# A change to a kernel

A Trainium2 kernel in raw Bass. Each change is traced through the code before it is run; then its result is given, and at the end why.

## The inputs

The reference program's inputs, by name, type and shape:

~~~text
L0_attn_hidden_states: float32 [4, 2048, 256]
L0_attn_in_proj_w: float32 [1024, 256]
L0_attn_conv_w: float32 [512, 4]
L0_attn_conv_b: float32 [512]
L0_attn_x_proj_w: float32 [96, 512]
L0_attn_dt_proj_w: float32 [512, 64]
L0_attn_dt_proj_b: float32 [512]
L0_attn_A_log: float32 [512, 16]
L0_attn_D_param: float32 [512]
L0_attn_out_proj_w: float32 [256, 512]
L0_ffn_wqkv: float32 [2, 256, 1536]
L0_ffn_q_scale: float32 [2, 64]
L0_ffn_k_scale: float32 [2, 64]
L0_ffn_wo: float32 [2, 512, 256]
L0_ffn_ln_g: float32 [2, 256]
L0_ffn_ln_b: float32 [2, 256]
L0_ffn_w1: float32 [2, 256, 1364]
L0_ffn_b1: float32 [2, 1364]
L0_ffn_w2: float32 [2, 682, 256]
L0_ffn_b2: float32 [2, 256]
L1_attn_Wq: float32 [256, 256]
L1_attn_bq: float32 [256]
L1_attn_Wk: float32 [256, 256]
L1_attn_bk: float32 [256]
L1_attn_Wv: float32 [256, 256]
L1_attn_bv: float32 [256]
L1_attn_gamma: float32 [256]
L1_attn_beta: float32 [256]
L1_ffn_gate_w: float32 [64, 256]
L1_ffn_gate_b: float32 [64]
L1_ffn_w1: float32 [64, 176, 256]
L1_ffn_w2: float32 [64, 256, 176]
L1_ffn_w3: float32 [64, 176, 256]
L1_ffn_ws1: float32 [352, 256]
L1_ffn_ws2: float32 [256, 352]
L1_ffn_ws3: float32 [352, 256]
~~~

## The kernel

This version passes the check below. Parts that the changes do not touch are left out, as marked.

~~~python
from contextlib import ExitStack
import numpy as np
import concourse.bass as bass
from concourse import mybir
from concourse.alu_op_type import AluOpType as ALU
F32 = mybir.dt.float32
BF16 = mybir.dt.bfloat16
I32 = mybir.dt.int32
ACT = mybir.ActivationFunctionType
AX = mybir.AxisListType
P = 128
B, L, D = 4, 2048, 256
T = B * L
NT = T // P
WPB = L // P
CH = 512
CT = CH // P
NC = T // CH
DH = D // P
# ... lines 20 to 23 left out
HID = int(D * 4 * 2 / 3)
NJ = -(-HID // P)
# ... lines 26 to 30 left out
SLOTS = 70
NS = 5
DI, NST, WC, R = 512, 16, 4, 64
Q = DI // P
CPB = L // CH
# ... lines 36 to 46 left out
BJ = -(-HID // NJ)
# ... lines 48 to 54 left out
def program(nc, A, out, book):
# ... lines 56 to 65 left out
    def rows(stage, slot, n, shift=0):
        at = (stage * SLOTS + slot) * P + shift
        return xs[at:at + n, :]
    with ExitStack() as top:
        def const(name, shape, dt=F32):
            return top.enter_context(nc.sbuf_tensor(name, shape, dt))
        ident = const("ident", [P, P])
# ... lines 73 to 77 left out
        with nc.cleanup_on_exit(), ExitStack() as ctx:
            mamba(nc, ctx, A, rows, x_in, ssm_out, ident, mhalf)
        for l in range(NL):
            with nc.cleanup_on_exit(), ExitStack() as ctx:
                attention(nc, ctx, A, rows, tabs, l, ident, identb, mhalf, xb_d)
            with nc.cleanup_on_exit(), ExitStack() as ctx:
                gated(nc, ctx, A, rows, l, ident, mhalf)
        with nc.cleanup_on_exit(), ExitStack() as ctx:
            route(nc, ctx, A, rows, x_in, ssm_out, xb_d, x1_d, xn1_d, y_d, kv_d, ident, mhalf, zrow)
        with nc.cleanup_on_exit(), ExitStack() as ctx:
            experts(nc, ctx, A, xb_d, y_d, ident)
        with nc.cleanup_on_exit(), ExitStack() as ctx:
            final(nc, ctx, A, x1_d, xn1_d, y_d, kv_d, out_rows, ident, mhalf)
def allocators(nc, ctx, tag=""):
    def sb(name, shape, dt=F32):
        return ctx.enter_context(nc.sbuf_tensor(name + tag, shape, dt))
    def ps(name, cols):
        return ctx.enter_context(nc.psum_tensor(name + tag, [P, cols], F32))
    def sem(name):
        return nc.alloc_semaphore(name + tag)
    return sb, ps, sem
def setup(nc, ctx, A, rows, tabs, ident, identb, mhalf, zrow):
    sb, ps, sem = allocators(nc, ctx)
# ... lines 101 to 104 left out
        sem(n) for n in ("id0", "zrow", "tab_load", "ltab", "zeros", "tabs"))
    s_id1 = sem("id1")
    with nc.Block() as block:
        @block.gpsimd
        def _(pool):
            pool.memset(zrow[:], 0.0).then_inc(s_zrow, 1)
            pool.memset(mhalf[:], -0.5)
            pool.memset(ident[:], 0.0)
            pool.memset(identb[:], 0.0).then_inc(s_id0, 1)
            pool.wait_ge(s_id0, 1)
            for m in (ident, identb):
# ... lines 116 to 118 left out
        def _(dve):
            dve.wait_ge(s_load, 16 * (1 + 6 * NL))
            for l in range(NL):
                dve.tensor_tensor(out=ltab[:, l], in0=base[:], in1=fac[:, l:l + 1, :].to_broadcast([P, WPB, 4 * DK]),
                                  op=ALU.mult).then_inc(s_ltab, 1)
        @block.sync
        def _(sp):
            sp.dma_start(base[:], A["c_rotary"].rearrange("w p c -> p w c")).then_inc(s_load, 16)
            for l in range(NL):
                for q, nm in enumerate(("L0_ffn_q_scale", "L0_ffn_k_scale")):
                    s = A[nm][l:l + 1, :]
                    o = 2 * q * DK
                    for dst, src in ((o, s), (o + DK, s[:, HK:DK]), (o + DK + HK, s[:, 0:HK])):
                        n = src.shape[1]
                        sp.dma_start(fac[:, l, dst:dst + n], src.to_broadcast([P, n])).then_inc(s_load, 16)
            sp.wait_ge(s_zrow, 1)
            for s in range(NS - 1):
                for b in range(B):
                    sp.dma_start(rows(s, tile_slot(b * WPB), 1, -1), zrow[0:1, :]).then_inc(s_zeros, 16)
            for l in range(NL):
                sp.wait_ge(s_ltab, l + 1)
                sp.dma_start(tabs[l * L:(l + 1) * L, :].rearrange("(w p) c -> p w c", p=P),
                             ltab[:, l]).then_inc(s_tabs, 16)
            sp.wait_ge(s_zeros, 16 * (NS - 1) * B)
# ... lines 143 to 158 stand in the diff
    xT = sb("mxT", [P, DH, CH])
# ... lines 160 to 200 stand in the diff
                ins.then_inc(done, 1)
            def in_x(f, q):
                if q < 2:
# ... lines 204 to 307 stand in the diff
        def _(act):
            def turn(f):
                act.wait_ge(s_tr, f + 1)
                for h in range(DH):
                    ins = act.activation(xT[:, h], p_f[h][:], ACT.Copy)
                ins.then_inc(s_xT, 1)
            def in_x(f, q):
                if q == 0:
                    act.wait_ge(s_carry, f + 1)
                act.wait_ge(s_inx, 4 * f + q + 1)
# ... lines 318 to 354 stand in the diff
                act.wait_ge(s_ea, f + 1)
                act.activation(ee[:], ee[:], ACT.Ln, bias=one[:]).then_inc(s_ln, 1)
            def front(f, n):
# ... lines 358 to 400 stand in the diff
                act.wait_ge(s_op, 2 * e + half + 1)
                act.activation(so[:, 2 * half:2 * half + 2].rearrange("p j d -> p (j d)"), p_f[half][:],
                               ACT.Copy).then_inc(s_so, 1)
# ... lines 404 to 423 stand in the diff
        def _(dve):
            def norm_a(c):
                dve.wait_ge(s_x, 16 * (c + 1))
                for j in range(CT):
                    ins = dve.bn_stats(nst[:, j], xin[:, j])
                ins.then_inc(s_nst, 1)
                dve.wait_ge(s_nst, c + 1)
                for j in range(CT):
                    ins = dve.bn_aggr(nmv[:, j], nst[:, j])
                ins.then_inc(s_nmv, 1)
                dve.wait_ge(s_nmv, c + 1)
                dve.tensor_scalar(nrs[:], nmv[:, :, 1], 1e-5, None, ALU.add).then_inc(s_nva, 1)
            def norm_b(c):
                dve.wait_ge(s_nrs, c + 1)
                for j in range(CT):
                    ins = dve.tensor_scalar(xin[:, j], xin[:, j], nmv[:, j, 0:1], nrs[:, j:j + 1], ALU.subtract,
                                            ALU.mult)
                ins.then_inc(s_nrm, 1)
# ... lines 442 to 577 stand in the diff
                if c > 0:
                    sp.wait_ge(s_tr, c)
                    sp.wait_ge(s_sxn, 16 * c)
                sp.dma_start(xin[:], tiles(x_in[c * CH:(c + 1) * CH, :])).then_inc(s_x, 16)
            def store_xn(c):
                sp.wait_ge(s_nrm, c + 1)
                sp.dma_start(tiles(rows(0, chunk_slot(c), CH)), xin[:]).then_inc(s_sxn, 16)
# ... lines 585 to 618 stand in the diff
    wo = sb("wo", [P, INNER // P, D])
    hx = [sb(f"hx{k}", [P, D]) for k in range(2)]
    tab = [sb(f"tab{k}", [P, 4, DK]) for k in range(2)]
    msk = [sb(f"msk{k}", [P, 2 * P], BF16) for k in range(2)]
    res = [sb(f"res{k}", [P, D]) for k in range(2)]
    xo = [sb(f"xo{k}", [P, D]) for k in range(2)]
    hT = sb("hT", [P, DH, P])
    sq = sb("sq", [P, 2 * INNER])
    n2 = [sb(f"n2{k}", [P, 2 * H]) for k in range(2)]
    rn = [sb(f"rn{k}", [P, 2 * H]) for k in range(2)]
# ... lines 629 to 637 left out
    p_qk, p_v, p_s, p_t, p_o = (ps(n, w) for n, w in (
# ... lines 639 to 642 left out
    s_w, s_none, s_zeros, s_zeroed = (sem(n) for n in ("a_weights", "a_none", "a_zeros", "a_zeroed"))
# ... lines 644 to 659 left out
    with nc.Block() as block:
        @block.tensor
        def _(pe):
            def turn_in(f):
# ... lines 664 to 666 left out
                for c in range(DH):
                    ins = pe.transpose(p_v[:, c * P:(c + 1) * P], hx[f % 2][:, c * P:(c + 1) * P], ident[:])
# ... lines 669 to 691 left out
            def scores(t, half):
# ... lines 693 to 706 left out
                for a in range(2):
                    for w, there in enumerate((qkT[(t - 1) % RING], here)):
                        for g in range(2):
                            c = (2 * half + a) * P
                            at = ((2 * g + a) * 2 + w) * P
# ... lines 712 to 745 left out
            def project(t):
                pe.wait_ge(s_oTe, t + 1)
                for c in range(INNER // P):
                    ins = pe.matmul(p_o[:, 0:D], oT[:, c * P:(c + 1) * P], wo[:, c, :], start=(c == 0),
                                    stop=(c == INNER // P - 1))
                ins.then_inc(s_wo, 1)
# ... lines 752 to 778 left out
        def _(act):
            def turn_out(t):
# ... lines 781 to 783 left out
                act.activation(oT[:], p_o[:], ACT.Copy).then_inc(s_oTe, 1)
            def turn_in(f):
# ... lines 786 to 788 left out
                act.activation(hT[:].rearrange("p c t -> p (c t)"), p_v[:, 0:D], ACT.Copy).then_inc(s_hTe, 1)
# ... lines 790 to 803 left out
            def turn_prob(t, half):
# ... lines 805 to 809 left out
                act.activation(tf[:, 0:INNER], p_t[:, 0:INNER], ACT.Copy).then_inc(s_pa[half], 1)
            def turn_qk(f):
# ... lines 812 to 814 left out
                act.activation(qkT[f % RING][:], p_qk[:], ACT.Copy).then_inc(s_qkTe, 1)
# ... lines 816 to 820 left out
            def values(f):
# ... lines 822 to 824 left out
                act.activation(vv[f % RING][:], p_v[:], ACT.Copy).then_inc(s_ve, 1)
# ... lines 826 to 852 left out
        def _(dve):
            def divide(t):
# ... lines 855 to 860 left out
                dve.tensor_tensor(out=o_sb[:].rearrange("p (h c) -> p h c", h=H),
                                  in0=p_o[:].rearrange("p (h c) -> p h c", h=H),
                                  in1=rden[:].unsqueeze(2).to_broadcast([P, H, DK]), op=ALU.mult).then_inc(s_o, 1)
# ... lines 864 to 876 left out
            def residual(t):
# ... lines 878 to 881 left out
                dve.tensor_tensor(out=xo[t % 2][:], in0=p_o[:, 0:D], in1=res[t % 2][:], op=ALU.add).then_inc(s_xo, 1)
# ... lines 883 to 889 left out
            def rotate(f):
# ... lines 891 to 907 left out
                dve.tensor_reduce(n2[k][:], sq[:].rearrange("p (h c) -> p h c", c=DK), AX.X, ALU.add).then_inc(s_n2, 1)
# ... lines 909 to 946 left out
        def _(sp):
            def load_tile(f):
# ... lines 949 to 955 left out
                at = (l * WPB + f % WPB) * P
# ... lines 957 to 985 left out
def gated(nc, ctx, A, rows, l, ident, mhalf):
    sb, ps, sem = allocators(nc, ctx, f"_{l}")
    w1 = sb("w1", [P, DH, 2 * HID])
    w2 = sb("w2", [BJ, NJ, D])
    b1 = sb("b1", [BJ, 2, NJ])
    b2 = sb("b2", [P, D])
# ... lines 992 to 995 left out
    st, mv, rstd = sb("gst", [P, CT, 6]), sb("gmv", [P, CT, 2]), sb("grstd", [P, CT])
# ... lines 997 to 1001 left out
    s_w = sem("g_weights")
    s_h, s_r, s_out = ([sem(f"g_{n}{k}") for k in range(2)] for n in ("h", "r", "out"))
    s_tr, s_w1, s_w2, s_gelu = (sem("g_" + n) for n in ("tr", "w1", "w2", "gelu"))
    s_st, s_mv, s_var, s_rs, s_norm, s_hT, s_hid, s_y, s_rb = (
        sem("g_" + n) for n in ("st", "mv", "var", "rs", "norm", "hT", "hid", "y", "rb"))
    with nc.Block() as block:
        @block.sync
        def _(sp):
# ... lines 1010 to 1017 left out
            for j in range(NJ):
                n = BLK[j]
                sp.dma_start(w2[0:n, j, :], A["L0_ffn_w2"][l, j * BJ:j * BJ + n, :]).then_inc(s_w, 16)
                for q in range(2):
                    at = q * HID + j * BJ
# ... lines 1023 to 1092 left out
        def _(dve):
# ... lines 1094 to 1119 left out
            def gate(c, j):
                n, k = BLK[j], j % 2
                if j == 0 and c > 0:
                    dve.wait_ge(s_w2, 2 * c)
                dve.wait_ge(s_gelu, NJ * c + j + 1)
                dve.scalar_tensor_tensor(out=hid[0:n, j], in0=p_a[k][0:n, :], scalar=b1[0:n, 0, j:j + 1],
                                         in1=gg[k][0:n, :], op0=ALU.add, op1=ALU.mult).then_inc(s_hid, 1)
# ... lines 1127 to 1161 left out
def route(nc, ctx, A, rows, x_in, ssm_out, xb_d, x1_d, xn1_d, y_d, kv_d, ident, mhalf, zrow):
    sb, ps, sem = allocators(nc, ctx)
    x, s0, f0 = sb("rx", [P, CT, D]), sb("rs0", [P, CT, D]), sb("rf0", [P, CT, D])
    st, mv, rs = sb("rst", [P, CT, 6]), sb("rmv", [P, CT, 2]), sb("rrs", [P, CT])
    xe = [sb(f"xe{k}", [P, CT, EXT]) for k in range(2)]
    xT = sb("rxT", [P, DH, CH])
# ... lines 1168 to 1171 left out
    cs = sb("rcs", [P, CT, 2, D])
# ... lines 1173 to 1199 left out
    p_h = [ps(f"rp_h{k}", CH) for k in range(2)]
    lg = p_l[:, 0:CT * NE].rearrange("p (j e) -> p j e", j=CT)
    s_w, s_x, s_cs, s_sx1, s_sz, s_kvo, s_y0 = (
        sem("r_" + n) for n in ("weights", "x", "cs", "sx1", "sz", "kvo", "y0"))
    s_sxn, s_disp = ([sem(f"r_{n}{k}") for k in range(2)] for n in ("sxn", "disp"))
    s_tr, s_kp, s_ksum, s_kvsum, s_lg, s_pos, s_sp, s_z = (
        sem("r_" + n) for n in ("tr", "kp", "ksum", "kvsum", "lg", "pos", "sp", "z"))
    s_sf, s_xT, s_kg, s_vg, s_lex, s_sg, s_zs = (sem("r_" + n) for n in ("sf", "xT", "kg", "vg", "lex", "sg", "zs"))
    s_sm, s_x1, s_st, s_mv, s_va, s_ln, s_ka, s_krs, s_kvst, s_lmx, s_lsub = (
        sem("r_" + n) for n in ("sm", "x1", "st", "mv", "va", "ln", "ka", "krs", "kvst", "lmx", "lsub"))
    s_lsum, s_lrec, s_sc, s_sb, s_m8, s_m6, s_mr, s_mkf, s_mb, s_ms, s_ma = (
        sem("r_" + n) for n in ("lsum", "lrec", "sc", "sb", "m8", "m6", "mr", "mkf", "mb", "ms", "ma"))
    s_sl, s_sw, s_s8, s_so, s_idx, s_tk, s_tw, s_sh = (
# ... lines 1213 to 1571 left out
def experts(nc, ctx, A, xb_d, y_d, ident):
    sb, ps, sem = allocators(nc, ctx)
    EB, U, AHEAD = EI // 2, 8, 4
# ... lines 1575 to 1577 left out
    xT = [sb(f"exT{k}", [P, DH, P]) for k in range(2)]
# ... lines 1579 to 1583 left out
    s_x, s_w, s_add = ([sem(f"e_{n}{k}") for k in range(U)] for n in ("x", "w", "add"))
    s_tr, s_up, s_dn, s_xT, s_sg, s_far, s_idx, s_hd, s_yb = (
# ... lines 1586 to 1682 left out
def final(nc, ctx, A, x1_d, xn1_d, y_d, kv_d, out_rows, ident, mhalf):
    sb, ps, sem = allocators(nc, ctx)
    xn, x1, ym = ([sb(f"{n}{k}", [P, CT, D]) for k in range(CPB)] for n in ("fxn", "fx1", "fym"))
    cs = [sb(f"fcs{k}", [P, CT, 2, D]) for k in range(2)]
    kv = sb("fkv", [P, 2 * D])
    xT = sb("fxT", [P, DH, CH])
# ... lines 1689 to 1698 left out
    st, mv, rs = sb("fst", [P, CT, 6]), sb("fmv", [P, CT, 2]), sb("frs", [P, CT])
    p_tr, p_q, p_t2, p_o = (ps(n, CT * D) for n in ("fp_tr", "fp_q", "fp_t2", "fp_o"))
    s_w, s_kv, s_ones = (sem("f_" + n) for n in ("weights", "kv", "ones"))
    s_xn, s_x1, s_ym = ([sem(f"f_{n}{k}") for k in range(CPB)] for n in ("xn", "x1", "ym"))
    s_cs, s_out = ([sem(f"f_{n}{k}") for k in range(2)] for n in ("cs", "out"))
    s_tr, s_qp, s_t2, s_o, s_xT, s_qg, s_qrT, s_sy = (
        sem("f_" + n) for n in ("tr", "qp", "t2", "o", "xT", "qg", "qrT", "sy"))
    s_qa, s_qrs, s_zz, s_ze, s_rz, s_os, s_re, s_st, s_mv, s_va, s_ln, s_ga, s_be, s_sy1 = (
        sem("f_" + n) for n in ("qa", "qrs", "zz", "ze", "rz", "os", "re", "st", "mv", "va", "ln", "ga", "be", "sy1"))
    s_qr, s_zt, s_rs, s_fin = (sem("f_" + n) for n in ("qr", "zt", "rs", "fin"))
    with nc.Block() as block:
# ... lines 1710 to 1742 left out
        def _(pe):
            def queries(f):
# ... lines 1745 to 1755 left out
                for j in range(CT):
                    dst = p_q[:, j * D:(j + 1) * D]
# ... lines 1758 to 1901 left out
    half = np.arange(0, DK, 2, dtype=np.float32)
# ... lines 1903 to 1907 left out
    scale = base[None, :] ** ((t - L // 2) / np.float32(P // 2)).astype(np.float32)[:, None]
    scale = np.concatenate([scale, scale], axis=-1)
# ... lines 1910 to 1917 left out
    sel = np.broadcast_to((np.arange(96)[:, None] % 32 == np.arange(32)[None, :])[:, :, None], (96, 32, P))
# ... lines 1919 to 1936 left out
        A = {k: nc.dram_tensor(f"in_{k}", v.shape, mybir.dt.from_np(v.dtype), kind="ExternalInput").ap()
             for k, v in arrays.items()}
# ... lines 1939 to 1942 left out
~~~

## The check

Each version is built for the chip and then run in the instruction-level simulator with its race detector on. The run must end, and the outputs must be finite and agree with the reference within bounds. A version can fail by a data race, a semaphore race, a deadlock, NaN or inf, wrong values, a read of memory that it has not written, or a refusal by the build. The simulator fills memory that was never written with NaN and refuses most reads of bytes that still belong to an earlier tile.

## Change 1, to the kernel above

~~~diff
--- before.py
+++ after.py
@@ -143,16 +143,20 @@
             sp.wait_ge(s_tabs, 16 * NL)
 def mamba(nc, ctx, A, rows, x_in, ssm_out, ident, mhalf):
     sb, ps, sem = allocators(nc, ctx)
-    NB, LAG = 4, 2
+    NG, BANKS, STEPS = 4, 4, Q * 4
+    TILES = STEPS * 4
+    dl_d = nc.dram_tensor("delta_rows", [2, DI, CH], F32).ap()
+    du_d = nc.dram_tensor("drive_rows", [2, DI, CH], F32).ap()
+    bc_d = nc.dram_tensor("bc_rows", [2, 2 * NST, CH], F32).ap()
     w_in = sb("w_in", [P, DH, 2 * DI])
     w_xp = sb("w_xp", [P, Q, R + 2 * NST])
-    w_bc = sb("w_bc", [P, Q, 3, 2 * NST])
     w_dt = sb("w_dt", [R, DI])
     w_out = sb("w_out", [P, Q, D])
     cw = sb("cw", [P, Q, WC])
     cb, dtb, dpar = (sb(n, [P, Q]) for n in ("cb", "dtb", "dpar"))
-    am = sb("am", [P, Q, NST])
-    sel = sb("sel", [96, 2 * NST, P], BF16)
+    am = sb("am", [P, Q, 4, NG])
+    skipw = sb("skipw", [P, Q, P])
+    fold = sb("fold", [P, 32])
     one = sb("one", [P, 1])
     xin = sb("xin", [P, CT, D])
     nst, nmv, nrs = sb("nst", [P, CT, 6]), sb("nmv", [P, CT, 2]), sb("nrs", [P, CT])
@@ -160,41 +164,43 @@
     xr = sb("xr", [P, Q, WC - 1 + CH])
     cv = sb("cv", [P, Q, CH])
     xd = sb("xd", [R, CH])
-    bc, bcr = sb("bc", [96, CH]), sb("bcr", [96, CH])
-    bct = sb("bct", [96, CH], BF16)
-    bc3 = [sb(f"bc3{k}", [96, CH], BF16) for k in range(2)]
-    ee = sb("ee", [P, Q, CH])
-    uu, sz, dl, du, da = ([sb(f"{n}{k}", [P, Q, CH]) for k in range(2)] for n in ("uu", "sz", "dl", "du", "da"))
-    hh = [sb(f"hh{k}", [P, Q, CH]) for k in range(NB)]
-    cs = [sb(f"cs{k}", [P, CH]) for k in range(NB)]
-    hlast = sb("hlast", [P, NST, Q])
+    bcs = sb("bcs", [96, CH])
+    ee, dl, du = (sb(n, [P, Q, CH]) for n in ("ee", "dl", "du"))
+    uu, sz = ([sb(f"{n}{k}", [P, Q, CH]) for k in range(2)] for n in ("uu", "sz"))
+    brep, crep = ([sb(f"{n}{k}", [P, NG, CH]) for k in range(2)] for n in ("brep", "crep"))
+    dlrep, durep = ([sb(f"{n}{k}", [P, 4, CH]) for k in range(2)] for n in ("dlrep", "durep"))
+    db, hh = ([sb(f"{n}{k}", [P, 4, CH]) for k in range(2)] for n in ("db", "hh"))
+    hlast = sb("hlast", [P, TILES])
     so = sb("so", [P, CT, D])
-    p_acc = ps("p_acc", Q * CH)
-    p_b, p_c = ps("p_b", CH), ps("p_c", CH)
+    p_h = ps("p_h", BANKS * CH)
+    p_acc, p_cv = ps("p_acc", CH), ps("p_cv", CH)
     p_f = [ps(f"p_f{k}", CH) for k in range(2)]
-    s_w, s_x, s_sxn, s_st = (sem(n) for n in ("m_weights", "m_x", "m_sxn", "m_st"))
-    s_one, s_aexp, s_nst, s_nmv, s_nva, s_nrs, s_nrm = (
-        sem("m_" + n) for n in ("one", "aexp", "nst", "nmv", "nva", "nrs", "nrm"))
-    s_aneg = sem("m_aneg")
-    s_tr, s_inx, s_inz, s_xp, s_bc, s_dt, s_bn, s_cn, s_ac, s_op = (
-        sem("m_" + n) for n in ("tr", "inx", "inz", "xp", "bc", "dt", "bn", "cn", "ac", "op"))
-    s_xT, s_xr, s_zr, s_u, s_xd, s_bcs, s_rl, s_ea, s_ln, s_sz, s_ex, s_ce, s_so = (
-        sem("m_" + n) for n in ("xT", "xr", "zr", "u", "xd", "bcs", "rl", "ea", "ln", "sz", "ex", "ce", "so"))
-    s_carry, s_tap, s_b1, s_r1, s_b2, s_r2, s_b3c, s_sp, s_du, s_db, s_sc, s_yu = (
-        sem("m_" + n) for n in ("carry", "tap", "b1", "r1", "b2", "r2", "b3c", "sp", "du", "db", "sc", "yu"))
-    s_hl, s_hc, s_yz = (sem("m_" + n) for n in ("hl", "hc", "yz"))
+    s_w, s_x, s_sxn, s_st, s_dw, s_bw = (sem("m_" + n) for n in ("weights", "x", "sxn", "st", "dw", "bw"))
+    s_rep, s_bcr = ([sem(f"m_{n}{k}") for k in range(2)] for n in ("rep", "bcr"))
+    s_one, s_aexp, s_aneg, s_skipw, s_fold = (sem("m_" + n) for n in ("one", "aexp", "aneg", "skipw", "fold"))
+    s_nst, s_nmv, s_nva, s_nrs, s_nrm = (sem("m_" + n) for n in ("nst", "nmv", "nva", "nrs", "nrm"))
+    s_tr, s_inx, s_inz, s_xp, s_dt, s_ac, s_op = (sem("m_" + n) for n in ("tr", "inx", "inz", "xp", "dt", "ac", "op"))
+    s_xT, s_xr, s_zr, s_u, s_sz, s_xd, s_rl, s_ea, s_ln, s_hl, s_ex, s_so = (
+        sem("m_" + n) for n in ("xT", "xr", "zr", "u", "sz", "xd", "rl", "ea", "ln", "hl", "ex", "so"))
+    s_carry, s_tap, s_cv, s_sc, s_hc, s_yz = (sem("m_" + n) for n in ("carry", "tap", "cv", "sc", "hc", "yz"))
+    s_sp, s_du, s_db = (sem("m_" + n) for n in ("sp", "du", "db"))
+    def kept(i):
+        b, at = i // (CPB * TILES), i % (CPB * TILES)
+        return b * (CPB - 1) * TILES + at + 1
     with nc.Block() as block:
         @block.tensor
         def _(pe):
             def turn(f):
+                if f > 0:
+                    pe.wait_ge(s_rl, 4 * f)
+                if f > 2:
+                    pe.wait_ge(s_so, 2 * (f - 2))
                 pe.wait_ge(s_nrm, f + 1)
-                if f > 0:
-                    pe.wait_ge(s_zr, 4 * f)
                 for h in range(DH):
                     for j in range(CT):
                         ins = pe.transpose(p_f[h][:, j * P:(j + 1) * P], xin[:, j, h * P:(h + 1) * P], ident[:])
                 ins.then_inc(s_tr, 1)
-            def project(f, q, o, done):
+            def project(q, o, done):
                 for h in range(DH):
                     ins = pe.matmul(p_f[q % 2][:], w_in[:, h, o + q * P:o + (q + 1) * P], xT[:, h], start=(h == 0),
                                     stop=(h == DH - 1))
@@ -204,104 +210,78 @@
                     pe.wait_ge(s_xT, f + 1)
                 else:
                     pe.wait_ge(s_xr, 4 * f + q - 1)
-                project(f, q, 0, s_inx)
+                project(q, 0, s_inx)
             def in_z(f, q):
                 if q < 2:
                     pe.wait_ge(s_xr, 4 * f + q + 3)
-                    if f > 1:
-                        pe.wait_ge(s_so, 2 * (f - 2) + q + 1)
                 else:
-                    pe.wait_ge(s_rl, 4 * f + q + 1)
-                project(f, q, DI, s_inz)
+                    pe.wait_ge(s_zr, 4 * f + q - 1)
+                project(q, DI, s_inz)
             def x_proj(f, k):
-                pe.wait_ge(s_zr, 4 * f + 2)
+                if f > 1:
+                    pe.wait_ge(s_so, 2 * (f - 2) + 2)
                 pe.wait_ge(s_u, f + 1)
                 for q in range(Q):
-                    ins = pe.matmul(p_f[0][0:R, :], w_xp[:, q, 0:R], uu[k][:, q], start=(q == 0), stop=(q == Q - 1))
+                    ins = pe.matmul(p_f[0][0:96, :], w_xp[:, q, :], uu[k][:, q], start=(q == 0), stop=(q == Q - 1))
                 ins.then_inc(s_xp, 1)
-            def bc_proj(f, k):
-                for q in range(Q):
-                    ins = pe.matmul(p_f[1][0:96, :], w_bc[:, q].rearrange("p r n -> p (r n)"), uu[k][:, q],
-                                    start=(q == 0), stop=(q == Q - 1))
-                ins.then_inc(s_bc, 1)
             def dt_proj(f, q):
-                if q == 0:
-                    pe.wait_ge(s_xd, f + 1)
-                elif q == 1:
-                    pe.wait_ge(s_bcs, f + 1)
-                else:
+                pe.wait_ge(s_xd, f + 1)
+                if q >= 2:
                     pe.wait_ge(s_rl, 4 * f + q - 1)
-                pe.matmul(p_f[q % 2][:], w_dt[:, q * P:(q + 1) * P], xd[:], start=True, stop=True).then_inc(s_dt, 1)
+                pe.matmul(p_f[(q + 1) % 2][:], w_dt[:, q * P:(q + 1) * P], xd[:], start=True, stop=True).then_inc(s_dt, 1)
             def front(f, n):
                 k = f % 2
                 if n == 0:
                     turn(f)
-                elif n in (1, 2):
-                    in_x(f, 2 * n - 2)
-                    in_x(f, 2 * n - 1)
-                elif n == 5:
+                    in_x(f, 0)
+                    in_x(f, 1)
+                elif n == 1:
+                    in_x(f, 2)
+                    in_x(f, 3)
                     in_z(f, 0)
                     in_z(f, 1)
+                elif n == 2:
+                    in_z(f, 2)
+                    in_z(f, 3)
+                elif n == 7:
+                    x_proj(f, k)
                 elif n == 8:
-                    x_proj(f, k)
-                elif n == 9:
-                    bc_proj(f, k)
-                elif n in (10, 11):
-                    dt_proj(f, 2 * n - 20)
-                    dt_proj(f, 2 * n - 19)
-                elif n in (12, 13):
-                    in_z(f, n - 10)
-            def cast(c, n):
-                g = c * NST + n
-                if n == 0:
-                    pe.wait_ge(s_b3c, c + 1)
-                if g > 0:
-                    pe.wait_ge(s_db, g)
-                pe.matmul(p_b[:], sel[:, n, :], bc3[c % 2][:], start=True, stop=True).then_inc(s_bn, 1)
-                if g > 0:
-                    pe.wait_ge(s_ce, g)
-                pe.matmul(p_c[:], sel[:, NST + n, :], bc3[c % 2][:], start=True, stop=True).then_inc(s_cn, 1)
-            def add_state(c, n):
-                g = c * NST + n
-                if n == 0 and c > 0:
-                    pe.wait_ge(s_yu, c)
-                pe.wait_ge(s_hc, g + 1)
-                for q in range(Q):
-                    ins = pe.matmul(p_acc[:, q * CH:(q + 1) * CH], ident[:], hh[g % NB][:, q], start=(n == 0),
-                                    stop=(n == NST - 1), skip_group_check=True)
+                    for q in range(Q):
+                        dt_proj(f, q)
+            def add_states(c, q, g):
+                s = (c * Q + q) * NG + g
+                if g == 0:
+                    if s > 0:
+                        pe.wait_ge(s_yz, c * Q + q)
+                    pe.matmul(p_acc[:], skipw[:, q], uu[c % 2][:, q], start=True, stop=False, skip_group_check=True)
+                pe.wait_ge(s_hc, 4 * s + 4)
+                for j in range(4):
+                    ins = pe.matmul(p_acc[32 * j:32 * j + 32, :], fold[:], hh[s % 2][:, j], start=False,
+                                    stop=(g == NG - 1), skip_group_check=True)
                 ins.then_inc(s_ac, 1)
             def out_proj(e, half):
-                k = e % 2
-                pe.wait_ge(s_yz, e + 1)
+                pe.wait_ge(s_yz, 4 * e + 4)
                 if e + 2 < NC:
-                    pe.wait_ge(s_xr, 4 * (e + 2) + 4)
-                else:
-                    pe.wait_ge(s_zr, 4 * NC)
-                if e + 1 == NC:
+                    pe.wait_ge(s_zr, 4 * (e + 2) + 4)
+                elif e + 1 == NC:
                     pe.wait_ge(s_so, 2 * e)
                 for j in (2 * half, 2 * half + 1):
                     for q in range(Q):
-                        ins = pe.matmul(p_f[half][:, (j % 2) * D:(j % 2 + 1) * D], uu[k][:, q, j * P:(j + 1) * P],
+                        ins = pe.matmul(p_f[half][:, (j % 2) * D:(j % 2 + 1) * D], uu[e % 2][:, q, j * P:(j + 1) * P],
                                         w_out[:, q, :], start=(q == 0), stop=(q == Q - 1))
                 ins.then_inc(s_op, 1)
             pe.wait_ge(s_w, 16 * WLOADS)
-            for n in range(NST):
+            for n in range(STEPS):
                 front(0, n)
+            pe.wait_ge(s_skipw, 1)
+            pe.wait_ge(s_fold, 1)
             for c in range(NC):
-                cast(c, 0)
-                for n in range(NST):
-                    if n + 1 < NST:
-                        cast(c, n + 1)
-                    if n >= LAG:
-                        add_state(c, n - LAG)
-                    elif c > 0:
-                        add_state(c - 1, n - LAG + NST)
-                    if n in (3, 4) and c > 0:
-                        out_proj(c - 1, n - 3)
+                for n in range(STEPS):
                     if c + 1 < NC:
                         front(c + 1, n)
-            for n in range(NST - LAG, NST):
-                add_state(NC - 1, n)
+                    if n in (4, 5) and c > 0:
+                        out_proj(c - 1, n - 4)
+                    add_states(c, n // NG, n % NG)
             out_proj(NC - 1, 0)
             out_proj(NC - 1, 1)
         @block.scalar
@@ -318,37 +298,32 @@
                 act.activation(xr[:, q, WC - 1:], p_f[q % 2][:], ACT.Copy).then_inc(s_xr, 1)
             def in_z(f, q, k):
                 if q == 0 and f > 1:
-                    act.wait_ge(s_yz, f - 1)
+                    act.wait_ge(s_yz, 4 * (f - 1))
                 act.wait_ge(s_inz, 4 * f + q + 1)
                 act.activation(sz[k][:, q], p_f[q % 2][:], ACT.Copy).then_inc(s_zr, 1)
-            def silu_u(f, k):
+            def silus(f, k):
                 if f > 1:
                     act.wait_ge(s_op, 2 * (f - 1))
-                act.wait_ge(s_tap, 4 * f + 4)
+                act.wait_ge(s_cv, 4 * f + 4)
                 for q in range(Q):
                     ins = act.activation(uu[k][:, q], cv[:, q], ACT.Silu, bias=cb[:, q:q + 1])
                 ins.then_inc(s_u, 1)
-            def silu_z(f, k):
                 act.wait_ge(s_zr, 4 * f + 4)
                 act.activation(sz[k][:], sz[k][:], ACT.Silu).then_inc(s_sz, 1)
             def x_proj(f):
                 if f > 0:
                     act.wait_ge(s_dt, 4 * f)
+                    act.wait_ge(s_bw, 16 * f)
                 act.wait_ge(s_xp, f + 1)
-                act.activation(xd[:], p_f[0][0:R, :], ACT.Copy).then_inc(s_xd, 1)
-            def bc_proj(f):
-                if f > 0:
-                    act.wait_ge(s_b3c, f)
-                act.wait_ge(s_bc, f + 1)
-                act.activation(bc[:], p_f[1][0:96, :], ACT.Copy).then_inc(s_bcs, 1)
-            def dt_proj(f, q, k):
+                act.activation(xd[:], p_f[0][0:R, :], ACT.Copy)
+                act.activation(bcs[R:96, :], p_f[0][R:96, :], ACT.Copy).then_inc(s_xd, 1)
+            def dt_proj(f, q):
                 if q == 0 and f > 0:
-                    act.wait_ge(s_sp, f)
-                if q == 0 and f > 1:
-                    act.wait_ge(s_ex, NST * (f - 1))
+                    act.wait_ge(s_du, 4 * f)
+                    act.wait_ge(s_dw, 16 * 8 * f)
                 act.wait_ge(s_dt, 4 * f + q + 1)
-                act.activation(ee[:, q], p_f[q % 2][:], ACT.Abs, bias=dtb[:, q:q + 1])
-                act.activation(dl[k][:, q], p_f[q % 2][:], ACT.Relu, bias=dtb[:, q:q + 1]).then_inc(s_rl, 1)
+                act.activation(ee[:, q], p_f[(q + 1) % 2][:], ACT.Abs, bias=dtb[:, q:q + 1])
+                act.activation(dl[:, q], p_f[(q + 1) % 2][:], ACT.Relu, bias=dtb[:, q:q + 1]).then_inc(s_rl, 1)
             def softplus(f):
                 act.wait_ge(s_rl, 4 * f + 4)
                 act.activation(ee[:], ee[:], ACT.Exp, scale=-1.0).then_inc(s_ea, 1)
@@ -358,43 +333,41 @@
                 k = f % 2
                 if n == 0:
                     turn(f)
-                elif n in (1, 2):
-                    in_x(f, 2 * n - 2)
-                    in_x(f, 2 * n - 1)
-                elif n == 5:
+                    in_x(f, 0)
+                    in_x(f, 1)
+                elif n == 1:
+                    in_x(f, 2)
+                    in_x(f, 3)
                     in_z(f, 0, k)
                     in_z(f, 1, k)
+                elif n == 2:
+                    in_z(f, 2, k)
+                    in_z(f, 3, k)
+                elif n == 6:
+                    silus(f, k)
                 elif n == 7:
-                    silu_u(f, k)
+                    x_proj(f)
                 elif n == 8:
-                    x_proj(f)
+                    for q in range(Q):
+                        dt_proj(f, q)
                 elif n == 9:
-                    bc_proj(f)
-                elif n in (10, 11):
-                    dt_proj(f, 2 * n - 20, k)
-                    dt_proj(f, 2 * n - 19, k)
-                elif n == 12:
-                    in_z(f, 2, k)
                     softplus(f)
-                elif n == 13:
-                    in_z(f, 3, k)
-                elif n == 14:
-                    silu_z(f, k)
-            def decay(c, n):
-                g, k = c * NST + n, c % 2
-                if n == 0:
-                    act.wait_ge(s_sp, c + 1)
-                if g > 1:
-                    act.wait_ge(s_sc, g - 1)
-                for q in range(Q):
-                    ins = act.activation(da[g % 2][:, q], dl[k][:, q], ACT.Exp, scale=am[:, q, n:n + 1])
-                ins.then_inc(s_ex, 1)
-            def c_row(c, n):
-                g = c * NST + n
-                if g >= NB:
-                    act.wait_ge(s_hc, g - NB + 1)
-                act.wait_ge(s_cn, g + 1)
-                act.activation(cs[g % NB][:], p_c[:], ACT.Copy).then_inc(s_ce, 1)
+            def save_last(i):
+                act.wait_ge(s_hc, i + 1)
+                if i // TILES % CPB != CPB - 1:
+                    at = (i % BANKS + 1) * CH - 1
+                    act.activation(hlast[:, i % TILES:i % TILES + 1], p_h[:, at:at + 1], ACT.Copy).then_inc(s_hl, 1)
+                    act.wait_ge(s_hl, kept(i))
+            def decay(c, q, g):
+                use = c * Q + q
+                if g == 0:
+                    act.wait_ge(s_rep[use % 2], 128 * (use // 2 + 1))
+                for j in range(4):
+                    i = (use * NG + g) * 4 + j
+                    if i >= BANKS:
+                        save_last(i - BANKS)
+                    act.activation(p_h[:, (i % BANKS) * CH:(i % BANKS + 1) * CH], dlrep[use % 2][:, j], ACT.Exp,
+                                   scale=am[:, q, j, g:g + 1]).then_inc(s_ex, 1)
             def out_proj(e, half):
                 if half == 0 and e > 0:
                     act.wait_ge(s_st, 16 * e)
@@ -404,20 +377,16 @@
             act.wait_ge(s_w, 16 * WLOADS)
             act.wait_ge(s_one, 1)
             act.activation(am[:], am[:], ACT.Exp).then_inc(s_aexp, 1)
-            for n in range(NST):
+            for n in range(STEPS):
                 front(0, n)
             act.wait_ge(s_aneg, 1)
             for c in range(NC):
-                decay(c, 0)
-                c_row(c, 0)
-                for n in range(NST):
-                    if n + 1 < NST:
-                        decay(c, n + 1)
-                        c_row(c, n + 1)
-                    if n in (3, 4) and c > 0:
-                        out_proj(c - 1, n - 3)
+                for n in range(STEPS):
+                    decay(c, n // NG, n % NG)
                     if c + 1 < NC:
                         front(c + 1, n)
+                    if n in (4, 5) and c > 0:
+                        out_proj(c - 1, n - 4)
             out_proj(NC - 1, 0)
             out_proj(NC - 1, 1)
         @block.vector
@@ -442,136 +411,125 @@
             def carry(f):
                 if f % CPB == 0:
                     if f > 0:
-                        dve.wait_ge(s_tap, 4 * f)
+                        dve.wait_ge(s_cv, 4 * f)
                     dve.memset(xr[:, :, 0:WC - 1], 0.0).then_inc(s_carry, 1)
                 else:
-                    dve.wait_ge(s_tap, 4 * f)
+                    dve.wait_ge(s_cv, 4 * f)
                     dve.tensor_copy(xr[:, :, 0:WC - 1], xr[:, :, CH:CH + WC - 1]).then_inc(s_carry, 1)
-            def tap(f, i):
-                if i == 0:
-                    if f > 0:
-                        dve.wait_ge(s_u, f)
-                    dve.wait_ge(s_xr, 4 * f + 4)
-                else:
-                    dve.wait_ge(s_tap, 4 * f + i)
-                for q in range(Q):
-                    if i == 0:
-                        ins = dve.tensor_scalar(cv[:, q], xr[:, q, 0:CH], cw[:, q, 0:1], None, ALU.mult)
-                    else:
-                        ins = dve.scalar_tensor_tensor(out=cv[:, q], in0=xr[:, q, i:i + CH], scalar=cw[:, q, i:i + 1],
-                                                       in1=cv[:, q], op0=ALU.mult, op1=ALU.add)
-                ins.then_inc(s_tap, 1)
-            def split(f, k):
-                dve.wait_ge(s_bcs, f + 1)
-                dve.tensor_copy(bct[:], bc[:]).then_inc(s_b1, 1)
-                if f > 1:
-                    dve.wait_ge(s_cn, NST * (f - 1))
-                dve.tensor_copy(bc3[k][0:32, :], bc[0:32, :])
-                dve.wait_ge(s_b1, f + 1)
-                dve.tensor_tensor(out=bcr[:], in0=bc[:], in1=bct[:], op=ALU.subtract).then_inc(s_r1, 1)
-                dve.wait_ge(s_r1, f + 1)
-                dve.tensor_copy(bct[:], bcr[:]).then_inc(s_b2, 1)
-                dve.tensor_copy(bc3[k][32:64, :], bcr[32:64, :])
-                dve.wait_ge(s_b2, f + 1)
-                dve.tensor_tensor(out=bcr[64:96, :], in0=bcr[64:96, :], in1=bct[64:96, :],
-                                  op=ALU.subtract).then_inc(s_r2, 1)
-                dve.wait_ge(s_r2, f + 1)
-                dve.tensor_copy(bc3[k][64:96, :], bcr[64:96, :]).then_inc(s_b3c, 1)
-            def delta_u(f, k):
-                dve.wait_ge(s_ln, f + 1)
-                dve.tensor_tensor(out=dl[k][:], in0=dl[k][:], in1=ee[:], op=ALU.add).then_inc(s_sp, 1)
-                dve.wait_ge(s_sp, f + 1)
-                dve.tensor_tensor(out=du[k][:], in0=dl[k][:], in1=uu[k][:], op=ALU.mult).then_inc(s_du, 1)
+            def convolve(f, q):
+                m = 3 * (4 * f + q)
+                if q == 0 and f > 0:
+                    dve.wait_ge(s_u, f)
+                if 4 * f + q > 0:
+                    dve.wait_ge(s_cv, 4 * f + q)
+                dve.wait_ge(s_xr, 4 * f + q + 1)
+                dve.tensor_scalar(p_cv[:], xr[:, q, 0:CH], cw[:, q, 0:1], None, ALU.mult).then_inc(s_tap, 1)
+                for i in (1, 2):
+                    dve.wait_ge(s_tap, m + i)
+                    dve.scalar_tensor_tensor(out=p_cv[:], in0=xr[:, q, i:i + CH], scalar=cw[:, q, i:i + 1], in1=p_cv[:],
+                                             op0=ALU.mult, op1=ALU.add).then_inc(s_tap, 1)
+                dve.wait_ge(s_tap, m + 3)
+                dve.scalar_tensor_tensor(out=cv[:, q], in0=xr[:, q, 3:3 + CH], scalar=cw[:, q, 3:4], in1=p_cv[:],
+                                         op0=ALU.mult, op1=ALU.add).then_inc(s_cv, 1)
             def front(f, n):
-                k = f % 2
-                if n == 1:
-                    carry(f)
-                elif n in (3, 4, 5, 6):
-                    tap(f, n - 3)
-                elif n == 9:
-                    split(f, k)
-                elif n == 13:
-                    delta_u(f, k)
-            def drive(c, n):
-                g = c * NST + n
-                if n == 0:
-                    dve.wait_ge(s_du, c + 1)
-                if g >= NB:
-                    dve.wait_ge(s_ac, g - NB + 1)
-                dve.wait_ge(s_bn, g + 1)
-                dve.tensor_tensor(out=hh[g % NB][:], in0=du[c % 2][:],
-                                  in1=p_b[:].unsqueeze(1).to_broadcast([P, Q, CH]), op=ALU.mult).then_inc(s_db, 1)
-            def scan(c, n):
-                g, first = c * NST + n, c % CPB == 0
+                if n in (2, 3, 4, 5):
+                    convolve(f, n - 2)
+                if n == 5 and f + 1 < NC:
+                    carry(f + 1)
+            def scan(i):
+                c, s, j = i // TILES, i // 4, i % 4
+                first = c % CPB == 0
+                bank = p_h[:, (i % BANKS) * CH:(i % BANKS + 1) * CH]
+                if j == 0:
+                    dve.wait_ge(s_db, s + 1)
                 if not first:
-                    dve.wait_ge(s_hl, g - NST + 1)
-                dve.wait_ge(s_ex, g + 1)
-                dve.wait_ge(s_db, g + 1)
-                for q in range(Q):
-                    ins = dve.tensor_tensor_scan(out=hh[g % NB][:, q], data0=da[g % 2][:, q], data1=hh[g % NB][:, q],
-                                                 initial=0.0 if first else hlast[:, n, q:q + 1],
-                                                 op0=ALU.mult, op1=ALU.add)
-                ins.then_inc(s_sc, 1)
-            def skip(e):
-                k = e % 2
-                dve.wait_ge(s_ac, NST * (e + 1))
-                for q in range(Q):
-                    ins = dve.scalar_tensor_tensor(out=uu[k][:, q], in0=uu[k][:, q], scalar=dpar[:, q:q + 1],
-                                                   in1=p_acc[:, q * CH:(q + 1) * CH], op0=ALU.mult, op1=ALU.add)
-                ins.then_inc(s_yu, 1)
+                    dve.wait_ge(s_hl, kept(i - TILES))
+                dve.wait_ge(s_ex, i + 1)
+                dve.tensor_tensor_scan(out=bank, data0=bank, data1=db[s % 2][:, j],
+                                       initial=0.0 if first else hlast[:, i % TILES:i % TILES + 1], op0=ALU.mult,
+                                       op1=ALU.add).then_inc(s_sc, 1)
+            def weigh(i):
+                c, s, j = i // TILES, i // 4, i % 4
+                if s % STEPS == 0 and j == 0:
+                    dve.wait_ge(s_bcr[c % 2], 128 * (c // 2 + 1))
+                if j == 0 and s > 1:
+                    dve.wait_ge(s_ac, s - 1)
+                dve.wait_ge(s_sc, i + 1)
+                dve.tensor_tensor(out=hh[s % 2][:, j], in0=p_h[:, (i % BANKS) * CH:(i % BANKS + 1) * CH],
+                                  in1=crep[c % 2][:, s % NG], op=ALU.mult).then_inc(s_hc, 1)
+            def gate(c, q):
+                dve.wait_ge(s_sz, c + 1)
+                dve.wait_ge(s_ac, (c * Q + q + 1) * NG)
+                dve.tensor_tensor(out=uu[c % 2][:, q], in0=p_acc[:], in1=sz[c % 2][:, q], op=ALU.mult).then_inc(s_yz, 1)
             dve.memset(one[:], 1.0).then_inc(s_one, 1)
             dve.wait_ge(s_w, 16 * WLOADS)
+            dve.tensor_reduce(fold[:], ident[:].rearrange("p (a m) -> p m a", a=4), AX.X, ALU.add).then_inc(s_fold, 1)
+            for q in range(Q):
+                ins = dve.tensor_scalar(skipw[:, q], ident[:], dpar[:, q:q + 1], None, ALU.mult)
+            ins.then_inc(s_skipw, 1)
             dve.wait_ge(s_aexp, 1)
             dve.tensor_scalar(am[:], am[:], -1.0, None, ALU.mult).then_inc(s_aneg, 1)
+            carry(0)
             norm_a(0)
             norm_b(0)
-            for n in range(NST):
+            for n in range(STEPS):
                 front(0, n)
             norm_a(1)
             norm_b(1)
+            scan(0)
             for c in range(NC):
-                drive(c, 0)
-                for n in range(NST):
-                    if n + 1 < NST:
-                        drive(c, n + 1)
-                    scan(c, n)
-                    if n == LAG - 1 and c > 0:
-                        skip(c - 1)
+                for n in range(STEPS):
+                    for j in range(4):
+                        i = (c * STEPS + n) * 4 + j
+                        if i + 1 < NC * TILES:
+                            scan(i + 1)
+                        weigh(i)
+                        use = c * Q + n // NG
+                        if n % NG == 0 and j == 1 and use > 0:
+                            gate((use - 1) // Q, (use - 1) % Q)
                     if c + 1 < NC:
                         front(c + 1, n)
-                    if n == 7 and c + 2 < NC:
+                    if n == 8 and c + 2 < NC:
                         norm_a(c + 2)
-                    if n == 10 and c + 2 < NC:
+                    if n == 11 and c + 2 < NC:
                         norm_b(c + 2)
-            skip(NC - 1)
+            gate(NC - 1, Q - 1)
         @block.gpsimd
         def _(pool):
             def rstd(c):
                 pool.wait_ge(s_nva, c + 1)
                 pool.tensor_tensor(out=nrs[:], in0=nrs[:], in1=mhalf[:, 0:CT], op=ALU.pow).then_inc(s_nrs, 1)
-            def weigh(c, n):
-                g = c * NST + n
-                b = g % NB
-                pool.wait_ge(s_sc, g + 1)
-                pool.tensor_copy(hlast[:, n].unsqueeze(2), hh[b][:, :, CH - 1:CH]).then_inc(s_hl, 1)
-                pool.wait_ge(s_ce, g + 1)
-                pool.wait_ge(s_hl, g + 1)
-                pool.tensor_tensor(out=hh[b][:], in0=hh[b][:], in1=cs[b][:].unsqueeze(1).to_broadcast([P, Q, CH]),
-                                   op=ALU.mult).then_inc(s_hc, 1)
-            def gate(e):
-                k = e % 2
-                pool.wait_ge(s_yu, e + 1)
-                pool.tensor_tensor(out=uu[k][:], in0=uu[k][:], in1=sz[k][:], op=ALU.mult).then_inc(s_yz, 1)
+            def delta(f, q):
+                k, m = f % 2, 4 * f + q
+                pool.wait_ge(s_ln, f + 1)
+                pool.tensor_tensor(out=dl[:, q], in0=dl[:, q], in1=ee[:, q], op=ALU.add).then_inc(s_sp, 1)
+                if f > 0 and q == 0:
+                    pool.wait_ge(s_dw, 128 * f)
+                pool.wait_ge(s_sp, m + 1)
+                pool.tensor_tensor(out=du[:, q], in0=dl[:, q], in1=uu[k][:, q], op=ALU.mult).then_inc(s_du, 1)
+            def drive(c, q, g):
+                use = c * Q + q
+                s = use * NG + g
+                if g == 0:
+                    pool.wait_ge(s_rep[use % 2], 128 * (use // 2 + 1))
+                if g == 0 and q == 0:
+                    pool.wait_ge(s_bcr[c % 2], 128 * (c // 2 + 1))
+                if s > 1:
+                    pool.wait_ge(s_sc, 4 * (s - 1))
+                pool.tensor_tensor(out=db[s % 2][:], in0=durep[use % 2][:],
+                                   in1=brep[c % 2][:, g:g + 1, :].to_broadcast([P, 4, CH]),
+                                   op=ALU.mult).then_inc(s_db, 1)
             rstd(0)
+            for q in range(Q):
+                delta(0, q)
             rstd(1)
             for c in range(NC):
-                for n in range(NST):
-                    weigh(c, n)
-                    if n == LAG - 1 and c > 0:
-                        gate(c - 1)
-                    if n == 7 and c + 2 < NC:
+                for n in range(STEPS):
+                    drive(c, n // NG, n % NG)
+                    if n in (10, 11, 12, 13) and c + 1 < NC:
+                        delta(c + 1, n - 10)
+                    if n == 10 and c + 2 < NC:
                         rstd(c + 2)
-            gate(NC - 1)
         @block.sync
         def _(sp):
             def load_x(c):
@@ -585,34 +543,72 @@
             def store_out(e):
                 sp.wait_ge(s_so, 2 * e + 2)
                 sp.dma_start(tiles(ssm_out[(e + 1) * CH:(e + 2) * CH, :]), so[:]).then_inc(s_st, 16)
+            def spread_bc(f):
+                k = f % 2
+                sp.wait_ge(s_xd, f + 1)
+                sp.dma_start(bc_d[k], bcs[R:96, :]).then_inc(s_bw, 16)
+                if f > 1:
+                    sp.wait_ge(s_db, STEPS * (f - 1))
+                    sp.wait_ge(s_hc, TILES * (f - 1))
+                sp.wait_ge(s_bw, 16 * (f + 1))
+                for a in range(4):
+                    for o, dst in ((0, brep[k]), (NST, crep[k])):
+                        sp.dma_start(dst[32 * a:32 * a + 32].rearrange("p g t -> p (g t)"),
+                                     bc_d[k, o + 4 * a:o + 4 * a + 4, :].rearrange("g t -> (g t)").unsqueeze(0)
+                                     .to_broadcast([32, NG * CH])).then_inc(s_bcr[k], 16)
+            def store_delta(f, q):
+                sp.wait_ge(s_du, 4 * f + q + 1)
+                sp.dma_start(dl_d[f % 2, q * P:(q + 1) * P, :], dl[:, q]).then_inc(s_dw, 16)
+                sp.dma_start(du_d[f % 2, q * P:(q + 1) * P, :], du[:, q]).then_inc(s_dw, 16)
+            def spread_delta(c, q):
+                use = c * Q + q
+                if use > 1:
+                    sp.wait_ge(s_ex, 16 * (use - 1))
+                    sp.wait_ge(s_db, NG * (use - 1))
+                sp.wait_ge(s_dw, 128 * (c + 1))
+                for a in range(4):
+                    for dst, src in ((dlrep, dl_d), (durep, du_d)):
+                        sp.dma_start(dst[use % 2][32 * a:32 * a + 32], src[c % 2, q * P:(q + 1) * P, :].rearrange(
+                            "(j p) t -> p j t", p=32)).then_inc(s_rep[use % 2], 16)
             sp.dma_start(w_in[:], A["L0_attn_in_proj_w"].rearrange("(c p) n -> p c n", p=P)).then_inc(s_w, 16)
             sp.dma_start(w_xp[:], A["L0_attn_x_proj_w"].rearrange("(q p) n -> p q n", p=P)).then_inc(s_w, 16)
-            for r in range(3):
-                sp.dma_start(w_bc[:, :, r, :],
-                             A["L0_attn_x_proj_w"][:, R:].rearrange("(q p) n -> p q n", p=P)).then_inc(s_w, 16)
             sp.dma_start(w_dt[:], A["L0_attn_dt_proj_w"]).then_inc(s_w, 16)
             sp.dma_start(w_out[:], A["L0_attn_out_proj_w"].rearrange("(q p) n -> p q n", p=P)).then_inc(s_w, 16)
             sp.dma_start(cw[:], A["L0_attn_conv_w"].rearrange("(q p) n -> p q n", p=P)).then_inc(s_w, 16)
             for dst, nm in ((cb, "L0_attn_conv_b"), (dtb, "L0_attn_dt_proj_b"), (dpar, "L0_attn_D_param")):
                 for q in range(Q):
                     sp.dma_start(dst[:, q:q + 1], A[nm].unsqueeze(1)[q * P:(q + 1) * P, :]).then_inc(s_w, 16)
-            sp.dma_start(am[:], A["L0_attn_A_log"].rearrange("(q p) n -> p q n", p=P)).then_inc(s_w, 16)
-            sp.dma_start(sel[:], A["c_select"]).then_inc(s_w, 16)
+            for a in range(4):
+                sp.dma_start(am[32 * a:32 * a + 32].rearrange("p q j g -> p (q j) g"),
+                             A["L0_attn_A_log"][:, 4 * a:4 * a + 4].rearrange("(r p) g -> p r g", p=32)).then_inc(s_w, 16)
             load_x(0)
             store_xn(0)
             load_x(1)
+            spread_bc(0)
+            for q in range(Q):
+                store_delta(0, q)
+            spread_delta(0, 0)
             store_xn(1)
             for c in range(NC):
+                spread_delta(c, 1)
                 if c + 2 < NC:
                     load_x(c + 2)
+                spread_delta(c, 2)
                 if c > 0:
                     store_out(c - 1)
-                if c + 2 < NC:
-                    store_xn(c + 2)
+                if c + 1 < NC:
+                    spread_bc(c + 1)
+                spread_delta(c, 3)
+                if c + 1 < NC:
+                    for q in range(Q):
+                        store_delta(c + 1, q)
+                        if q == 1 and c + 2 < NC:
+                            store_xn(c + 2)
+                    spread_delta(c + 1, 0)
             store_out(NC - 1)
             sp.wait_ge(s_sxn, 16 * NC)
             sp.wait_ge(s_st, 16 * NC)
-WLOADS = 22
+WLOADS = 21
 def attention(nc, ctx, A, rows, tabs, l, ident, identb, mhalf, xb_d):
     sb, ps, sem = allocators(nc, ctx, f"_{l}")
     wqkv = sb("wqkv", [P, DH, 3 * INNER])
~~~

### Trace

1. Hunks in order.
 - Allocation: `w_bc`, `sel`, `bc*`, `da`, `cs` go. `skipw`, `fold`, `bcs`, `brep/crep`, `dlrep/durep`, `db`, the new `hh`, three DRAM scratch tensors, `p_h` and `p_cv` arrive, and `p_acc` shrinks to one bank.
 - - Semaphores: new `s_dw`, `s_bw`, `s_rep`, `s_bcr`, `s_skipw`, `s_fold`, `s_cv` and helper `kept`.
 - PE: new `front` schedule, joint `x_proj`, `add_states` with `fold`.
 - ACT: `silus`, `save_last`, per-tile `decay` into PSUM.
 - DVE: `convolve`, `scan`, `weigh`, `gate`.
 - Pool: `delta`, `drive`.
 - SP: spreads through DRAM; `WLOADS` 22 to 21.

2. Constants: Q=4, NG=4, STEPS=16, TILES=64, NC=16, CPB=4. Loads: five weight DMAs, 3*4 bias columns, four `am` pieces = 21. This matches `WLOADS`.

3. Space. PSUM: 4 (`p_h`) + 1 + 1 + 2 = 8 banks, exactly full. SBUF bytes per partition:
 - `w_in` 8192, `w_xp` 1536, `w_dt` 2048, `w_out` 4096, `cw` 64, `am` 256, `skipw` 2048, `fold` 128: 18368.
 - `xin` 4096, `xT` 4096, `xr` 8240, `cv` 8192, `xd` 2048, `bcs` 2048: 47088.
 - `ee,dl,du` 24576: 71664. Four 32768 groups: 202736.
 - `hlast` 256, `so` 4096, small ones near 200: about 207290.
 
 The Trainium skill's SBUF page gives about 208 KiB usable, 212992. About 5700 remain for `ident` 512, `identb` and the constants in lines 73 to 77, which are left out. Likely fits, but the unseen constants prevent an exact total.

4. Layout. Is each partition 32a+p the same state and channel everywhere? `am` takes `[:, 4a:4a+4]` with r=(q j), so it holds channel 128q+32j+p, state 4a+g. `durep` takes row 128q+32j+p. `brep` takes row 4a+g, and `crep` row 16+4a+g, of the rows stored from `bcs[R:96]`. `fold[p,m]` is 1 where p%32==m, so `p_acc[32j:32j+32]` receives the sum over a for channels 32j+m. The four agree.

5. Accumulation. `skipw` opens with start=True over the full bank and all four quadrants, and later matmuls with start=False add per quadrant, as the PSUM rule on zero regions requires. The diagonal of `dpar` gives D*u. The next opening waits `s_yz` c*Q+q, so `gate` has read the bank. Outputs start at 0/32/64/96, which are legal column tiles.

6. Operands. `scan` has one PSUM tensor input (`bank`) and `db` in SBUF; `weigh`, `gate` and the taps also have one PSUM input each. PSUM writes are fp32. Pool ops touch only SBUF.

7. `p_h` ring. Can ACT overwrite tile i-4 early? `save_last(i-4)` waits `s_hc` i-3, so `weigh(i-4)` is complete. The copy then waits `s_hl` before the Exp. `kept`: i=0 gives 1, i=191 gives 192, i=256 gives 193; chunks 3, 7, ... store nothing, so counts match. `scan(64)` waits kept(0)=1. Its read of `hlast[0]` precedes `save_last(64)` through `s_hc`.

8. `hh` and `db`. `weigh` at s=2 waits `s_ac` 1, so step 0 has been consumed. `drive` at s=2 waits `s_sc` 4. In `scan`, `s_db` s+1 precedes the j=0 read. Closed by these counts.

9. Replicas. Eight DMAs of 16 give 128 per use. `spread_delta` for use 2 waits `s_ex` 16 and `s_db` 4, exactly use 0 finished. Because both consumers waited for use 0's full count, a later use cannot fill it. `spread_bc(2)` waits `s_db` 16 and `s_hc` 64, chunk 0 done.

10. DRAM scratch. `spread_delta(c,q)` waits `s_dw` 128(c+1); stores of c+1 are issued after `spread_delta(c,3)`, so no other increments help. Does `store_delta(2,0)` overwrite `dl_d[0]` under a read? It waits `s_du` 9; Pool gets there after every drive of chunk 0, each use having waited the full `s_rep`. For `bc_d[0]`, `spread_bc(2)` stores after `s_xd` 3. ACT reaches that after `save_last` saw chunk 0's weighs, and DVE waited `s_bcr[0]` before those. Both chains hold, though the second is indirect.

11. `dl`, `du`, `ee`, `bcs`. ACT `dt_proj(f,0)` waits `s_du` 4f and `s_dw` 128f; `x_proj` waits `s_bw` 16f before rewriting `bcs` and `s_dt` 4f for `xd`. Pool `delta` waits `s_ln`, then `s_sp` m+1 for its own result.

12. `p_f` banks. `turn(f)` waits `s_rl` 4f and `s_so` 2(f-2), the last out_proj being f-3. `in_z` q=0 waits `s_xr` 4f+3. `x_proj` waits `s_so` 2(f-1), out_proj(f-2). `dt_proj` uses bank (q+1)%2: q=0 takes bank 1 while ACT drains bank 0, q=1 takes bank 0 after `s_xd`, and q=2 waits 4f+1. The gap: `out_proj(14)` has neither the `s_zr` nor the `s_so` wait. It waits `s_yz` 60, raised after DVE scanned tile 962, which needed `s_ex` from ACT after its `dt_proj(15)`. `x_proj(15)` had already waited `s_so` 28. Covered.

13. `uu`, `sz`, `xr`, `cv`. `silus(f)` waits `s_op` 2(f-1), out_proj(f-2), issued at n=5 while silus is at n=6. `in_z` waits `s_yz` 4(f-1). `carry(f+1)` runs at n=5 after `s_cv` 4f+4, and ACT `in_x` waits `s_carry`. `convolve(f,0)` waits `s_u` f; `p_cv` is reused only after `s_cv`.

14. Prologue deadlock? DVE norm_b(0) needs rstd(0); front(0) then runs through PE and ACT. Pool delta(0) needs softplus(0), with no dependency on chunk 1, then rstd(1) frees norm_b(1). SP issues spread_bc(0), stores, spread_delta(0,0), then store_xn(1). `scan(0)` then has ex and db. It runs on.

15. Steady-state deadlock, chunk c. SP's `load_x(c+2)` needs turn(c+1), PE n=0. `spread_delta(c,2)` needs only n=3 finished. `store_out(c-1)` needs ACT n=5, `spread_bc(c+1)` ACT n=7, all within uses already spread. `spread_delta(c,3)` is issued before n=12. Deltas run at n=10..13; `store_xn(c+2)` needs norm_b at n=11, whose rstd is at Pool n=10 and norm_a at n=8. `spread_delta(c+1,0)` then needs n=11 done. DVE's `gate` at j=1 needs PE's previous step, whose `s_hc` is already given. PE front(n=1) waits for ACT n=1, which needs weighs of step n=0 only. No cycle. At c=15 there is no front, and `out_proj(15)` waits `s_so` 30.

16. Forecast. No fault was found. The riskiest new access is the reuse of `bc_d[k]` without a direct read wait, closed by `sp.wait_ge(s_xd, f + 1)` through ACT's `act.wait_ge(s_hc, i + 1)`. The remaining doubts are the SBUF margin and the builder's view of the 32-row accumulations. The version is expected to pass.

Verdict before the run: it passes the check (chance of passing: 82 in 100).

### Result

The version passed the check. It also gave the right result on a Trainium2 chip.

## Why change 1 passed

A near version deadlocked:

~~~text
DeadlockException: Deadlock detected!
simulate(): machine quiescent with 55 timeline(s) still parked — deadlock:
  core 0 I-13756: parked on SemWait { wait: SyncWait { sync_type: semaphore, id: 117, ant_name: Some("m_nva"), wait_mode: sem_ge_imm, wait_value: Some(3), wait_reg: None }, receive_overhead_ns: 35 }
  core 0 I-14717: parked on SemWait { wait: SyncWait { sync_type: semaphore, id: 146, ant_name: Some("m_du"), wait_mode: sem_ge_imm, wait_value: Some(5), wait_reg: None }, receive_overhead_ns: 0 }
[cut]
~~~

From that version to this one:

~~~diff
--- before.py
+++ after.py
@@ -527,7 +527,7 @@
                 for n in range(STEPS):
                     drive(c, n // NG, n % NG)
-                    if n in (9, 10, 11, 12) and c + 1 < NC:
-                        delta(c + 1, n - 9)
-                    if n == 8 and c + 2 < NC:
+                    if n in (10, 11, 12, 13) and c + 1 < NC:
+                        delta(c + 1, n - 10)
+                    if n == 10 and c + 2 < NC:
                         rstd(c + 2)
         @block.sync
~~~

The easiest place to break is the placement of Pool's `rstd(c + 2)` against the one-tile lead of `scan(i + 1)` on DVE. In chunk 0 at n=8, j=3, i is 35, so DVE issues `scan(36)`. Tile 36 is the first of step 9 and waits `s_db` 10. Only after it does `norm_a(2)` raise `s_nva` to 3.

The near version called `rstd(2)` right after `drive` of step 8. Pool then stood at `s_nva` 3 with `s_db` at 9, while DVE needed 10. The message shows the `m_nva` wait for 3. The wait for `m_du` 5 matches `store_delta(1, 0)`, since `delta(1, 0)` comes later on Pool. The DVE wait is not in the printed part of the message, so that side follows from the code.

Here `if n == 10 and c + 2 < NC:` puts the call after `drive` of steps 9 and 10. `scan(36)` can pass, and `norm_a(2)` raises the count. `norm_b(2)` at n=11 follows `scan(48)`, which needs `s_db` 13. Pool reaches that drive, because its deltas wait for ACT's softplus at n=9.

The deciding rule comes from the code: each engine's calls stand in program order, and a wait must not precede work that its producer needs. The diff also moves the deltas; their old place at n=9 does not close this cycle by the code, though that change alone was not run.

The trace in hindsight. The forecast was right. Two side remarks are false, without effect on the verdict. Step 12 says that `dt_proj` q=0 takes bank 1 "while ACT drains bank 0", but every `dt_proj` first waits at `pe.wait_ge(s_xd, f + 1)`, so ACT has already drained bank 0. Step 6 gives each tap one PSUM input, but the first tap, the `tensor_scalar` into `p_cv`, reads only `xr` and `cw` in SBUF. Step 15 decided it, but only partly: it records "whose rstd is at Pool n=10 and norm_a at n=8" and never counts that DVE at n=8 first needs `s_db` for step 9. It therefore does not show why n=10 works and n=8 does not. Step 16 names the reuse of `bc_d[k]` as the riskiest access; that chain holds, but the near run broke elsewhere. Step 3 rested partly on left-out constants. The pass settles the doubts about the SBUF total and the builder's view of the 32-row accumulations.

To carry over. When one engine runs a tile ahead and a side task crosses between it and another engine, write out the first trip in issue order, and check that the helper has already issued the input for the tile ahead before it waits on the side task.
